# A change to a kernel

A Trainium2 kernel in raw Bass. Each change is traced through the code before it is run; then its result is given, and at the end why.

## The inputs

From the reference program:

~~~python
kernel_name = 'mk_macaron_d2_jaxref_r8_6f1f97'
~~~

The reference program's inputs, by name, type and shape:

~~~text
L0_attn_x: float32 [2, 512, 256]
L0_attn_w_qkv: float32 [256, 768]
L0_attn_w_out: float32 [256, 256]
L0_attn_ln_scale: float32 [16]
L0_attn_ln_bias: float32 [16]
L0_ffn_weight: float32 [256, 256]
L0_ffn_lora_A: float32 [8, 16, 256]
L0_ffn_lora_B: float32 [8, 256, 16]
L0_ffn_router_w: float32 [8, 256]
L1_attn_Wq: float32 [256, 256]
L1_attn_Wk: float32 [256, 256]
L1_attn_Wv: float32 [256, 256]
L1_attn_Wo: float32 [256, 256]
L1_attn_lambda_q1: float32 [8]
L1_attn_lambda_k1: float32 [8]
L1_attn_lambda_q2: float32 [8]
L1_attn_lambda_k2: float32 [8]
L1_attn_subln_weight: float32 [16]
L1_ffn_gate_w: float32 [32, 256]
L1_ffn_w1: float32 [32, 256, 176]
L1_ffn_w2: float32 [32, 176, 256]
L1_ffn_w3: float32 [32, 256, 176]
L1_ffn_sw1: float32 [256, 352]
L1_ffn_sw2: float32 [352, 256]
L1_ffn_sw3: float32 [256, 352]
~~~

## The kernel

This version passes the check below. Parts that the changes do not touch are left out, as marked.

~~~python
from contextlib import ExitStack
import concourse.bass as bass
from concourse import mybir
F32 = mybir.dt.float32
BF16 = mybir.dt.bfloat16
U32 = mybir.dt.uint32
ALU = mybir.AluOpType
ACT = mybir.ActivationFunctionType
AX_X = mybir.AxisListType.X
P = 128
B, N, D = 2, 512, 256
T = B * N // P
TB = N // P
C = D // P
# ... lines 15 to 18 left out
HD = 16
MU = 4
RUNS = [(0, 3, 0, 1), (3, 3, 0, 2), (6, 2, 0, 0)]
KPARTS = 5
LAMBDA_INIT = 0.8 - 0.6 * 2.718281828459045 ** (-0.3 * 12)
SCALE1 = 8.0 ** -0.5
# ... lines 25 to 32 left out
class Chain:
    def __init__(self, eng, sem):
        self.eng, self.sem, self.n = eng, sem, 0
    def link(self, ins):
        ins.then_inc(self.sem, 1)
        self.n += 1
        self.eng.wait_ge(self.sem, self.n)
def macaron_kernel(nc, d, out):
    ctx = ExitStack()
    with ctx:
        def sb(name, shape, dt=F32):
            return ctx.enter_context(nc.sbuf_tensor(name, shape, dt))
        def sem(name):
            return ctx.enter_context(nc.semaphore(name))
        parts = [nc.dram_tensor(f"parts{n}", [2, B, D // w, KPARTS, w, N], BF16, kind="Internal").ap()
                 for n, w in enumerate((HD, HD // 2))]
        xbuf = [nc.dram_tensor(f"xbuf{n}", [SLOTS, ROW], F32, kind="Internal").ap() for n in range(2)]
        y_dram = [nc.dram_tensor(f"y{n}", [B * N + 2 * P, D], F32, kind="Internal").ap() for n in range(2)]
        X = sb("X", [P, T, D])
        XN = sb("XN", [P, T, D])
        XT = sb("XT", [P, C, B * N])
        V = sb("V", [P, T, D])
# ... lines 55 to 61 left out
        stack_mem = sb("stack_mem", [P, 8192])
        e_mem = sb("e_mem", [P, 4096])
# ... lines 64 to 72 left out
        tok = sb("tok", [P, T])
        empty = sb("empty", [P, 2, ROW])
# ... lines 75 to 81 stand in the diff
        mv = sb("mv", [P, T, 2])
        rv = sb("rv", [P, T])
# ... lines 84 to 98 left out
        nm = sb("nm", [P, 2, TB, MU])
        nmr = sb("nmr", [P, TB, MU])
        one = sb("one", [P, 1])
        turn = sb("turn", [P, 1])
# ... lines 103 to 115 left out
        PS = ctx.enter_context(nc.psum_tensor("PS", [P, 8, 512], F32))
        KS = [stack_mem[:, 2048 * r:2048 * r + 1024].bitcast(BF16).rearrange("p (m t) -> p m t", m=MU) for r in range(4)]
        QS = [stack_mem[:, 2048 * r + 1024:2048 * r + 2048].bitcast(BF16).rearrange("p (m t) -> p m t", m=MU) for r in range(4)]
        E = [e_mem[:, 2048 * r:2048 * r + 2048].rearrange("p (m t) -> p m t", m=MU) for r in range(2)]
        Y4 = [stack_mem[:, 512 * r:512 * r + 512] for r in range(4)]
        SQ = [stack_mem[:, 2048 + 512 * r:2560 + 512 * r] for r in range(2)]
        R1 = [stack_mem[:, 3072 + 512 * r:3584 + 512 * r] for r in range(2)]
        xn_mem = XN[:, :, :].rearrange("p t d -> p (t d)")
        PT = [[mem.bitcast(BF16).rearrange("p (x t) -> p x t", x=4) for mem in three] for three in (
            (stack_mem[:, 4096:5120], stack_mem[:, 5120:6144], stack_mem[:, 6144:7168]),
# ... lines 126 to 132 stand in the diff
        ZF = e_mem[:, 2560:2560 + 512]
        Z = ZF.rearrange("p (t e r) -> p t e r", t=4, e=LE)
        at = [0]
# ... lines 136 to 138 left out
        SRC = [take(stack_mem, TOPK * ROW).rearrange("p (k r) -> p k r", k=TOPK) for _ in range(2)]
        at[0] = 0
# ... lines 141 to 144 left out
        at[0] = 0
# ... lines 146 to 152 left out
        at[0] = 0
        HE = [[take(e_mem, INTER) for _ in range(2)] for _ in range(2)]
        GE = [[take(e_mem, INTER) for _ in range(2)] for _ in range(2)]
        rms = stack_mem[:, 0:4 * P].rearrange("p (k h) -> p k h", k=4)
# ... lines 157 to 170 stand in the diff
        rms_in rms_var rms_rstd
        g_logits g_shift g_exp g_mask g_pos g_weight g_copy g_scatter0 g_scatter1
        s_h s_silu s_g s_gt_psum s_gt s_out s_y y_stored
        e_xb0 e_xb1 e_xb2 e_xb3 e_w20 e_w21 e_w22 e_w23 e_meta e_xbt_psum e_xbt e_h e_silu e_g e_gt_psum e_gt e_out e_ob y_added stack_pad pool_turn sw13_in u0_masked u0_rec u1_rec u1_diff sp_mid u1_sp a0_full""".split()
        S = {n: sem(n) for n in names}
        stk = [sem(f"stack_in{r}") for r in range(4)]
        block = ctx.enter_context(nc.Block())
        def bc(ap, shape, dim):
            return ap.unsqueeze(dim).broadcast_to(shape)
# ... lines 180 to 186 stand in the diff
            sp.dma_start(LB[:, :], d["lb"]).then_inc(S["ffw_in"], 16)
            for dst, src in ((rope_c, "rope_c"), (rope_s, "rope_s"), (empty, "empty")):
                sp.dma_start(dst[:, :, :], d[src]).then_inc(S["const_in"], 16)
            sp.dma_start(WA[:, :, :], d["wa0"]).then_inc(S["attn0_in"], 16)
            for j, name in enumerate(("ln_scale", "ln_bias")):
                sp.dma_start(lnsb[:, j:j + 1], bc(d[name], [P // HD, HD], 0)).then_inc(S["attn0_in"], 16)
            sp.dma_start(SW2[:, :, :], d["sw2"]).then_inc(S["shared_in"], 16)
# ... lines 194 to 200 stand in the diff
                    sp.dma_start(xbuf[n].rearrange("(e s p) r -> p e s r", s=2, p=P)[:, :, s, :],
                                 bc(empty[:, s, :], [P, NE, ROW], 1)).then_inc(S["init_rows"], 16)
                sp.dma_start(y_dram[n][B * N:, :].rearrange("(s p) d -> p s d", p=P), empty[:, :, 0:D])\
                    .then_inc(S["init_rows"], 16)
# ... lines 205 to 211 stand in the diff
                    for h in range(C):
                        maps = slice(h * (P // w), (h + 1) * (P // w))
# ... lines 214 to 228 stand in the diff
                        sp.wait_ge(S["e_meta"], n * NE + e - NB + 1)
                        sp.wait_ge(S["e_xbt_psum"], n * NE + e - NB + 1)
# ... lines 231 to 241 left out
                        load(NB * h + k, k)
            def store_tiles(n):
# ... lines 244 to 275 stand in the diff
            max_rows(15, 3)
            sp.wait_ge(S["wo_psum"], 8)
# ... lines 278 to 281 left out
            sp.dma_start(out.rearrange("b n d -> (b n) d"), y_dram[1][0:B * N, :]).then_inc(S["final_store"], 16)
            sp.wait_ge(S["final_store"], 16)
        @block.tensor
        def _(pe):
            mm = nc.tensor.matmul
            def transposes(turn, ready, value):
                for tt in range(4):
                    pe.wait_ge(ready, value(tt))
                    for c in range(C):
                        for h in range(2):
                            t = 2 * tt + h
                            o = c * 256 + h * P
                            last = nc.tensor.transpose(PS[:, tt, o:o + P], XN[:, t, c * P:(c + 1) * P], ident[:, :])
                    last.then_inc(S["xt_psum"], 1)
# ... lines 296 to 299 left out
            def ffn(n):
                ln_transposes(2 * n)
                for g in range(2):
                    if g:
                        pe.wait_ge(S["ff_done"], 2 * n + 1)
                    for i in range(4):
                        t = 4 * g + i
                        if i % 2 == 0:
                            pe.wait_ge(S["xt_ready"], 4 * LN_TURN[2 * n] + t // 2 + 1)
# ... lines 309 to 312 left out
                    pe.wait_ge(S["xt_ready"], 4 * LN_TURN[2 * n] + 4)
# ... lines 314 to 317 left out
                    for i in range(4):
                        last = mm(PS[:, 4 + i, 0:D], ZS[:, i * P:(i + 1) * P], LB[:, :],
                                  start=False, stop=True, skip_group_check=True)
# ... lines 321 to 327 stand in the diff
                    pe.wait_ge(S["xt_ready"], 4 * (2 + 4 * k) + tt + 1)
                    for h in range(2):
                        for c in range(C):
# ... lines 331 to 333 left out
            def attn0():
                ln_transposes(1)
                pe.wait_ge(S["attn0_in"], 48)
                for s in range(T + 3):
                    if s < T:
                        pe.wait_ge(S["xt_ready"], 4 + s // 2 + 1)
# ... lines 340 to 348 left out
                    if t >= 0:
                        pe.wait_ge(S["a0_norm"], t + 1)
                        pe.wait_ge(S["xt_ready"], 8)
# ... lines 352 to 356 left out
                        last.then_inc(S["sp_psum"], 1)
# ... lines 358 to 364 left out
                def turn_rows(u, b, fresh):
# ... lines 366 to 368 left out
                    for i in range(TB):
                        last = nc.tensor.transpose(PS[:, 6 + b, i * P:(i + 1) * P], OS[:, b, i * P:(i + 1) * P], ident[:, :])
# ... lines 371 to 377 stand in the diff
                                pe.wait_ge(S["u0_square"], 8 * u + 2 * j + hp - 1)
                            elif hp == 0:
                                pe.wait_ge(S["a0_full"], T)
                                pe.wait_ge(S["a0_rope"], T)
# ... lines 382 to 389 stand in the diff
                        if j >= 2:
                            if j == 2:
# ... lines 392 to 406 left out
            def route(n):
                ln_transposes(3 + 2 * n)
                pe.wait_ge(S["shared_in"], 32)
                pe.wait_ge(S["sw13_in"], 16 * (n + 1))
                pe.wait_ge(S["xt_ready"], 4 * LN_TURN[3 + 2 * n] + 4)
# ... lines 412 to 455 left out
            def experts(n):
# ... lines 457 to 504 left out
                pe.wait_ge(S["w13_in"], 64)
# ... lines 506 to 516 left out
            def attn1():
                ln_transposes(4)
                pe.wait_ge(S["attn1_in"], 16)
                pe.wait_ge(S["xt_ready"], 4 * 5 + 4)
                for r in range(8):
                    b, x, half = r // 4, r // 2 % 2, r % 2
                    if r >= 2:
                        pe.wait_ge(S["sp_rest"], T + r - 1)
# ... lines 525 to 527 left out
                    last.then_inc(S["sp_psum"], 1)
                for t in range(T):
                    if t >= 2:
                        pe.wait_ge(S["a1_v"], t - 1)
# ... lines 532 to 544 stand in the diff
                    if not first:
                        pe.wait_ge(S["u1_rows"], w - 2)
                    for i in range(TB):
                        last = nc.tensor.transpose(MT[:, i * P:(i + 1) * P], mp[:, i, :, :].rearrange("p c m -> p (c m)"),
# ... lines 549 to 555 stand in the diff
                    last.then_inc(S["u1_av"], 1)
# ... lines 557 to 561 left out
                def unit(i4, u4, first=False, last=False):
# ... lines 563 to 566 left out
                    for j in range(TB):
                        if j == 1 and not final:
                            turn_maxima(u + 1, first and u4 < 2)
                        if j == 2 and not (first and u4 == 0):
                            if final:
                                pe.wait_ge(S["u1_rows"], u - 1)
# ... lines 573 to 589 stand in the diff
                            av(u, u4 % 2, j - 1)
                        elif not (first and u4 == 0):
# ... lines 592 to 603 stand in the diff
                    for u4 in range(4):
                        unit(i4, u4)
# ... lines 606 to 611 left out
            pe.wait_ge(S["const_in"], 16 * 8)
            pe.wait_ge(S["pool_const"], 4)
            pe.wait_ge(S["ffw_in"], 32)
# ... lines 615 to 624 left out
        @block.vector
# ... lines 626 to 634 stand in the diff
                ch.link(last)
                ch.link(v.tensor_scalar(rv[:, :], mv[:, :, 1], EPS, None, ALU.add))
                v.reciprocal(rv[:, :], rv[:, :]).then_inc(S["ln_var"], 1)
                dve.wait_ge(S["ln_rstd"], n + 1)
                for t in range(T):
# ... lines 640 to 646 stand in the diff
                    dve.wait_ge(S["ff_psum"], q + 1)
                    ch.link(v.tensor_reduce(m4[:, :], logits, AX_X, ALU.max))
                    v.tensor_tensor(el[:, :, :], logits, bc(m4[:, :], [P, 4, LE], 2), ALU.subtract)\
# ... lines 650 to 663 left out
                    v.tensor_tensor(Z, PS[:, 4:8, D:D + LE * RANK].rearrange("p t (e r) -> p t e r", e=LE),
                                    bc(g4[:, :, :], [P, 4, LE, RANK], 3), ALU.mult).then_inc(S["ff_z"], 1)
                    dve.wait_ge(S["ff_out"], q + 1)
                    x4 = X[:, 4 * g:4 * g + 4, :]
# ... lines 668 to 680 stand in the diff
                for s in range(T + 3):
                    if s < T:
                        r, i = s % 2, s % TB
# ... lines 684 to 696 left out
                    if 0 <= t < T:
# ... lines 698 to 702 left out
                        v.tensor_scalar(hs2[:, r, :], hs1[:, r, :], 1.0 / HD, None, ALU.mult).then_inc(S["a0_mean"], 1)
# ... lines 704 to 785 left out
            def weights(n, t):
                src = SRC[t % 2]
# ... lines 788 to 795 left out
            def shared(n):
# ... lines 797 to 802 left out
                def add(t):
# ... lines 804 to 816 left out
            def experts(n):
                def turned(e, k, fresh=False):
# ... lines 819 to 821 left out
                    v.tensor_copy(XBT[k % 2], PS[:, k % 2, :].rearrange("p (c s) -> p c s", c=C)).then_inc(S["e_xbt"], 1)
# ... lines 823 to 842 left out
                        step(NB * h + k, k, h)
# ... lines 844 to 853 stand in the diff
                v.tensor_reduce(m4[:, 1:2], lam[:, :], AX_X, ALU.add).then_inc(S["lam_sum"], 1)
                dve.wait_ge(S["lam_exp"], 1)
                ch.link(v.scalar_tensor_tensor(lam[:, 0:1], lam[:, 2:3], -LAMBDA_INIT, lam[:, 1:2], ALU.add, ALU.subtract))
                ch.link(v.tensor_scalar(subw[:, :], subw[:, :], 1.0 - LAMBDA_INIT, None, ALU.mult))
# ... lines 858 to 873 stand in the diff
                    v.reciprocal(rec[:, b, :, :], ot[:, :, :, HD]).then_inc(S["u1_rec"], 1)
                    dve.wait_ge(S["u1_rec"], u + 1)
                    v.tensor_tensor(amap[:, :, :, :], ot[:, :, :, 0:HD], bc(rec[:, b, :, :], [P, TB, MU, HD], 3), ALU.mult)\
# ... lines 877 to 879 left out
                    v.scalar_tensor_tensor(XN[:, TB * b:TB * b + TB, bass.ds(g * 32, 32)]
                                           .rearrange("p i (h e) -> p i h e", h=2),
                                           two[:, :, :, 1, :], lam[:, 0:1], two[:, :, :, 0, :], ALU.mult, ALU.add)\
                        .then_inc(S["u1_diff"], 1)
                def unit(i4, u4, first=False, last=False):
                    u = 4 * i4 + u4
# ... lines 886 to 894 stand in the diff
                    maximum(1, 1, x, True)
                for u4 in range(4):
                    unit(0, u4, first=True)
                with dve.Fori(1, 3) as i4:
                    for u4 in range(4):
                        unit(i4, u4)
                for u4 in range(4):
# ... lines 902 to 916 stand in the diff
                v.reciprocal(rms[:, 0:2, :], rms[:, 0:2, :]).then_inc(S["rms_var"], 1)
                dve.wait_ge(S["rms_rstd"], 1)
# ... lines 919 to 929 stand in the diff
            route(0)
# ... lines 931 to 935 left out
            experts(1)
# ... lines 937 to 947 stand in the diff
                evacuate_xt(LN_TURN[n])
            def ffn(n):
                layer_norm(2 * n)
                for g in range(2):
                    q = 2 * n + g
                    act.wait_ge(S["ff_shift"], q + 1)
                    act_fn(ep[:, :, 0:LE], el[:, :, :], ACT.Exp).then_inc(S["ff_exp"], 1)
                    act.wait_ge(S["ff_zt_psum"], q + 1)
                    act_fn(ZS, PS[:, 0, :], ACT.Copy).then_inc(S["ff_zt"], 1)
            def split_high(q, dst, full):
                act_fn(dst, full, ACT.Copy).then_inc(S["sp_high"], 1)
            def split_mid(q, r, dst, n):
                act.wait_ge(S["sp_rest"], q + 1)
                act_fn(dst, R1[r].rearrange("p (x t) -> p x t", x=n), ACT.Copy).then_inc(S["sp_mid"], 1)
            def attn0():
                layer_norm(1)
                act.wait_ge(S["attn0_in"], 48)
                for s in range(T + 4):
                    if s < T:
                        act.wait_ge(S["a0_proj"], s + 1)
                        act_fn(V[:, s, :], PS[:, 5 + 2 * (s % 2), 0:D], ACT.Copy).then_inc(S["a0_v"], 1)
                    t = s - 3
                    if 0 <= t < T:
                        act.wait_ge(S["sp_psum"], t + 1)
                        if t >= 2:
                            act.wait_ge(S["sp_rest"], t - 1)
# ... lines 974 to 979 left out
                    if 0 <= t < T:
# ... lines 981 to 983 left out
                        act_fn(SQ[t % 2], Y4[t % 4], ACT.Square).then_inc(S["a0_square"], 1)
                    t = s - 2
                    if 0 <= t < T:
# ... lines 987 to 989 left out
                        act_fn(hs4[:, t % 2, :], hs3[:, t % 2, :], ACT.Sqrt).then_inc(S["a0_rstd"], 1)
# ... lines 991 to 993 left out
                def output(u, b, fresh):
                    act.wait_ge(S["u0_av"], 4 * u + 4)
                    if not fresh:
                        act.wait_ge(S["u0_ot"], u - 1)
                    act_fn(OS[:, b, :], PS[:, 4 + b, :], ACT.Copy).then_inc(S["u0_os"], 1)
# ... lines 999 to 1004 stand in the diff
                                act.wait_ge(S["u0_av"], 4 * u + j - 3)
                            act_fn(EJ[j][:, 2 * hp:2 * hp + 2, 0:N - j * P], PS[:, 2 * hp:2 * hp + 2, 0:N - j * P],
# ... lines 1007 to 1016 left out
            def route(n):
                layer_norm(3 + 2 * n)
                act.wait_ge(S["g_shift"], n + 1)
                act_fn(pe_[:, :, 0:NE], pe_[:, :, 0:NE], ACT.Exp).then_inc(S["g_exp"], 1)
            def shared(n):
                def copy_rows(t):
                    if t >= 2:
                        act.wait_ge(S[f"g_scatter{t % 2}"], (n * 4 + t // 2) * TOPK * 16)
                    act_fn(SRC[t % 2][:, :, 0:D], bc(XN[:, t, :], [P, TOPK, D], 1), ACT.Copy).then_inc(S["g_copy"], 1)
                def silu(t):
# ... lines 1027 to 1030 left out
                    act_fn(HSH[t % 2], PS[:, t % 2, 0:SI], ACT.Silu).then_inc(S["s_silu"], 1)
# ... lines 1032 to 1045 left out
            def experts(n):
# ... lines 1047 to 1059 left out
                def step(e, k, first=False):
                    before = k - 1 if k else NB - 1
                    for s in range(2):
# ... lines 1063 to 1065 left out
                        act_fn(HE[k % 2][s], PS[:, 2 + 2 * (k % 2) + s, 0:INTER], ACT.Silu).then_inc(S["e_silu"], 1)
# ... lines 1067 to 1078 left out
            def attn1():
                layer_norm(4)
                act.wait_ge(S["lam_sum"], 1)
                act_fn(lam[:, 1:3], m4[:, 0:2], ACT.Exp).then_inc(S["lam_exp"], 1)
                for r in range(9):
                    if r < 8:
                        act.wait_ge(S["sp_psum"], T + r + 1)
# ... lines 1086 to 1088 left out
                for t in range(T):
                    act.wait_ge(S["a1_v_psum"], t + 1)
                    act_fn(V[:, t, :], PS[:, 6 + t % 2, 0:D], ACT.Copy).then_inc(S["a1_v"], 1)
                def max_rows(w, first=False):
# ... lines 1093 to 1095 left out
                    act_fn(mr[:, :], MT, ACT.Copy).then_inc(S["u1_mr"], 1)
                def output(u, b, fresh=False):
                    act.wait_ge(S["u1_av"], 4 * u + 4)
                    if not fresh:
                        act.wait_ge(S["u1_ot"], u - 1)
                    act_fn(OS[:, b, :], PS[:, 6, :], ACT.Copy).then_inc(S["u1_os"], 1)
# ... lines 1102 to 1114 stand in the diff
                max_rows(0, True)
                for u4 in range(4):
                    unit(0, u4, first=True)
                with act.Fori(1, 3) as i4:
                    for u4 in range(4):
                        unit(i4, u4)
                for u4 in range(4):
                    unit(3, u4, last=True)
# ... lines 1123 to 1129 stand in the diff
            route(0)
            shared(0)
# ... lines 1132 to 1137 left out
        def _(pool):
# ... lines 1139 to 1145 left out
            pool.wait_ge(S["const_in"], 16 * 8)
# ... lines 1147 to 1150 left out
            p.memset(VA[:, :, :, :, HD:HD + 1], 1.0).then_inc(S["pool_const"], 4)
            def split_low(q, r, mid, low, n):
                pool.wait_ge(S["sp_mid"], q + 1)
                p.tensor_tensor(low, R1[r].rearrange("p (x t) -> p x t", x=n), mid, ALU.subtract).then_inc(S["sp_parts"], 1)
            def attn0():
                for s in range(T + 4):
                    if s < T:
                        r = s % 2
                        pool.wait_ge(S["a0_rope"], s + 1)
                        if s >= 4:
                            pool.wait_ge(S["sp_psum"], s - 3)
                        p.tensor_tensor(Y4[s % 4], RT1[r], RT2[r], ALU.add).then_inc(S["a0_sum"], 1)
# ... lines 1163 to 1172 left out
                def unit(g, b, first=False):
# ... lines 1174 to 1176 left out
                    src = V[:, TB * b:TB * b + TB, bass.ds(g * (MU * HD), MU * HD)].rearrange("p i (m e) -> p i m e", m=MU)
                    p.tensor_tensor(VA[:, b, :, :, 0:HD], src, one[:, :].unsqueeze(2).unsqueeze(3)
                                    .broadcast_to([P, TB, MU, HD]), ALU.mult).then_inc(S["u0_va"], 1)
                    for j in range(TB):
                        pool.wait_ge(S["u0_square"], 8 * u + 2 * j + 2)
                        diag = EJ[j][:, :, 0:P]
                        p.tensor_tensor(diag, diag, bc(mask[:, :], [P, MU, P], 1), ALU.mult).then_inc(S["u0_masked"], 1)
# ... lines 1184 to 1197 left out
            def experts(n):
                def add(e, k, first=False):
# ... lines 1200 to 1204 left out
                    p.tensor_tensor(turn[:, :], one[:, :], one[:, :], ALU.mult).then_inc(S["pool_turn"], 1)
                    for s in range(2):
                        p.indirect_dma_start(y_dram[n], bass.IndirectOffsetOnAxis(ap=meta_i[:, k, s:s + 1], axis=0),
                                             OB[k][:, s, :], None, bounds_check=B * N + 2 * P - 1, oob_is_err=True,
                                             compute_op=ALU.add).then_inc(S["y_added"], 16)
# ... lines 1210 to 1212 left out
                with pool.Fori(1, NE // NB) as h:
                    for k in range(NB):
                        add(NB * h + k, k)
            def attn1():
# ... lines 1217 to 1222 stand in the diff
                    src = V[:, TB * b:TB * b + TB, bass.ds(g * 32, 32)].rearrange("p i (m e) -> p i m e", m=2)
                    p.tensor_tensor(VA[:, b, :, 0:2, 0:HD], src, one[:, :].unsqueeze(2).unsqueeze(3).broadcast_to([P, TB, 2, HD]), ALU.mult).then_inc(S["u1_va"], 1)
                def split_maxima(w, par, first=False):
                    pool.wait_ge(S["u1_maxed"], 16 * w + 16)
# ... lines 1227 to 1229 left out
                    p.tensor_tensor(mp[:, :, 0, :], neg, bc(one[:, :], [P, TB, MU], 2), ALU.mult).then_inc(S["u1_sp"], 1)
# ... lines 1231 to 1233 left out
                    p.tensor_tensor(mp[:, :, 1, :], nmr[:, :, :], bc(one[:, :], [P, TB, MU], 2), ALU.mult).then_inc(S["u1_sp"], 1)
# ... lines 1235 to 1304 left out
~~~

## The check

Each version is built for the chip and then run in the instruction-level simulator with its race detector on. The run must end, and the outputs must be finite and agree with the reference within bounds. A version can fail by a data race, a semaphore race, a deadlock, NaN or inf, wrong values, a read of memory that it has not written, or a refusal by the build. The simulator fills memory that was never written with NaN and refuses most reads of bytes that still belong to an earlier tile.

## Change 1, to the kernel above

~~~diff
--- before.py
+++ after.py
@@ -75,7 +75,7 @@
         rope_c = sb("rope_c", [P, TB, HD])
         rope_s = sb("rope_s", [P, TB, HD])
         lnsb = sb("lnsb", [P, 2])
-        subw = sb("subw", [P, HD])
+        subw = sb("subw", [P, 1])
         lamv = sb("lamv", [P, 4, 8])
         lam = sb("lam", [P, 8])
         st = sb("st", [P, T, 6])
@@ -126,7 +126,7 @@
             (xn_mem[:, 0:1024], xn_mem[:, 1024:2048], e_mem[:, 2048:3072]))]
         FULL = [e_mem[:, 3072 + 512 * r:3584 + 512 * r] for r in range(2)]
         EJ = [mem.rearrange("p (m t) -> p m t", m=MU) for mem in
-              (e_mem[:, 0:2048], e_mem[:, 2048:4096], stack_mem[:, 4096:6144], stack_mem[:, 6144:8192])]
+              (stack_mem[:, 0:2048], stack_mem[:, 2048:4096], e_mem[:, 0:2048], e_mem[:, 2048:4096])]
         RT1 = [e_mem[:, 512 * r:512 * r + 512] for r in range(2)]
         RT2 = [e_mem[:, 1024 + 512 * r:1536 + 512 * r] for r in range(2)]
         ZS = e_mem[:, 2048:2048 + 512]
@@ -157,14 +157,16 @@
         POS = PS[:, 5, 0:T * NE].rearrange("p (t e) -> p t e", t=T)
         MT = PS[0:3 * MU, 7, 0:N // 2].bitcast(BF16)
         LOG = PS[:, 4, 0:T * NE].rearrange("p (t e) -> p t e", t=T)
-        STORED = 16 * B * C * (3 + KPARTS)
+        STORED = 16 * C * (3 + KPARTS)
         STACK = 16 * 2 * len(RUNS)
-        names = """x_in ffw_in attn0_in attn1_in shared_in w13_in const_in x_back lam_in
+        RING = [(start + x) % 3 for start in (0, 1, 2, 1) for x in range(16)]
+        LAST = [next(k for k in range(1, 8) if RING[y - k] == RING[y]) for y in range(64)]
+        names = """x_in0 x_in1 x_in2 x_in3 ffw_in attn0_in attn1_in shared_in w13_in const_in lam_in
         pool_const init_rows dve_self act_self pool_self final_store
         ln_var ln_rstd xn_ready xt_psum xt_ready
         ff_psum ff_shift ff_exp ff_z ff_zt_psum ff_zt ff_out ff_done
         a0_proj a0_v a0_rope a0_sum a0_mean a0_center a0_square a0_var a0_rstd a0_norm
-        sp_psum sp_high sp_rest sp_parts sp_stored
+        sp_psum sp_high sp_rest sp_parts sp_stored0 sp_stored1
         u0_scores u0_square u0_e u0_av u0_os u0_ot u0_rows u0_va
         att_ready wo_psum res_done
         a1_v_psum a1_v u1_max u1_maxed u1_split u1_mt u1_mr u1_mrow u1_scores u1_exp u1_av u1_os u1_ot u1_rows u1_va lam_sum lam_exp
@@ -180,7 +182,11 @@
         LN_TURN = [0, 1, 3, 4, 5, 7]
         @block.sync
         def _(sp):
-            sp.dma_start(X[:, :, :], d["x"].rearrange("(t p) d -> p t d", p=P)).then_inc(S["x_in"], 16)
+            def load_x(src):
+                for q in range(4):
+                    sp.dma_start(X[:, 2 * q:2 * q + 2, :], src[2 * P * q:2 * P * (q + 1), :].rearrange("(t p) d -> p t d", p=P))\
+                        .then_inc(S[f"x_in{q}"], 16)
+            load_x(d["x"])
             for dst, src in ((ident, "ident"), (mask, "mask"), (trif, "trif"), (slot0, "slot0"), (tok, "tok")):
                 sp.dma_start(dst[:, :], d[src]).then_inc(S["const_in"], 16)
             sp.dma_start(WF[:, :, :], d["wf"]).then_inc(S["ffw_in"], 16)
@@ -194,7 +200,7 @@
             sp.dma_start(GW[:, :, :], d["gw"]).then_inc(S["shared_in"], 16)
             for j, name in enumerate(("lq1", "lk1", "lq2", "lk2")):
                 sp.dma_start(lamv[:, j, :], bc(d[name], [P, 8], 0)).then_inc(S["lam_in"], 16)
-            sp.dma_start(subw[:, :], bc(d["subln"], [P, HD], 0)).then_inc(S["lam_in"], 16)
+            sp.dma_start(subw[:, :], bc(d["subln"], [P // HD, HD], 0)).then_inc(S["lam_in"], 16)
             sp.wait_ge(S["const_in"], 16 * 8)
             for n in range(2):
                 for s in range(2):
@@ -205,7 +211,14 @@
             q = NE * C * 2 * INTER // 4
             for j in range(4):
                 sp.dma_start(W13[:, j * q:(j + 1) * q], d["w13"][:, j * q:(j + 1) * q]).then_inc(S["w13_in"], 16)
-            def store_parts(n):
+            def load_stack(n, slot, g, b):
+                w = parts[n].shape[4]
+                for first, count, cq, ck in RUNS:
+                    for dst, x, c in ((QS, 0, cq), (KS, 1, ck)):
+                        src = parts[n][x, b, bass.ds(g * MU, MU), c:c + count, :, :]
+                        sp.dma_start(dst[slot][w * first:w * (first + count), :, :],
+                                     src.rearrange("m c i t -> (c i) m t")).then_inc(stk[slot], 16)
+            def first_stacks(n, units):
                 w = parts[n].shape[4]
                 for b in range(B):
                     sp.wait_ge(S["sp_parts"], T * n + 4 * (b + 1))
@@ -214,15 +227,10 @@
                         for x in range(2):
                             for slot in range(KPARTS if x else 3):
                                 sp.dma_start(parts[n][x, b, maps, slot, :, :], PT[b][slot % 3][:, 2 * x + h, :])\
-                                    .then_inc(S["sp_stored"], 16)
-                sp.wait_ge(S["sp_stored"], STORED * (n + 1))
-            def load_stack(n, slot, g, b):
-                w = parts[n].shape[4]
-                for first, count, cq, ck in RUNS:
-                    for dst, x, c in ((QS, 0, cq), (KS, 1, ck)):
-                        src = parts[n][x, b, bass.ds(g * MU, MU), c:c + count, :, :]
-                        sp.dma_start(dst[slot][w * first:w * (first + count), :, :],
-                                     src.rearrange("m c i t -> (c i) m t")).then_inc(stk[slot], 16)
+                                    .then_inc(S[f"sp_stored{b}"], 16)
+                    sp.wait_ge(S[f"sp_stored{b}"], STORED * (n + 1))
+                    for slot, g in units[b]:
+                        load_stack(n, slot, g, b)
             def experts(n):
                 def load(e, k, first=False):
                     if not (first and n == 0):
@@ -244,32 +252,27 @@
                 for t in range(T):
                     sp.wait_ge(S["s_y"], n * T + t + 1)
                     sp.dma_start(y_dram[n][t * P:(t + 1) * P, :], X[:, t, :]).then_inc(S["y_stored"], 16)
-            store_parts(0)
-            load_stack(0, 0, 0, 0)
-            load_stack(0, 1, 0, 1)
+            first_stacks(0, [[(2, 0)], [(3, 0)]])
             with sp.Fori(1, 4) as g:
                 for b in range(B):
                     sp.wait_ge(S["u0_scores"], 16 * g + 8 * b - 8)
-                    load_stack(0, b, g, b)
+                    load_stack(0, 2 + b, g, b)
             sp.wait_ge(S["wo_psum"], 4)
             sp.dma_start(SW13, d["sw13"]).then_inc(S["sw13_in"], 16)
             sp.dma_start(WA[:, :, :], d["wa1"]).then_inc(S["attn1_in"], 16)
             store_tiles(0)
             experts(0)
             sp.wait_ge(S["y_added"], 16 * 2 * NE)
-            sp.dma_start(X[:, :, :], y_dram[0][0:B * N, :].rearrange("(t p) d -> p t d", p=P))\
-                .then_inc(S["x_back"], 16)
-            store_parts(1)
+            load_x(y_dram[0])
             def max_rows(u, slot):
                 sp.wait_ge(S["u1_mr"], u + 1)
                 sp.dma_start(QS[slot][64:67, :, :], mr[:, :]).then_inc(S["u1_mrow"], 16)
-            for u in range(4):
-                load_stack(1, u, u // 2, u % 2)
+            first_stacks(1, [[(0, 0), (2, 1)], [(1, 0), (3, 1)]])
             max_rows(0, 0)
             max_rows(1, 1)
             with sp.Fori(0, 3) as i:
                 for r in range(4):
-                    sp.wait_ge(S["u1_scores"], 32 * i + 8 * r + 8)
+                    sp.wait_ge(S["u1_scores"], 64 * i + 16 * r + 16)
                     load_stack(1, r, 2 * i + 2 + r // 2, r % 2)
                     max_rows(4 * i + r + 2, (r + 2) % 4)
             max_rows(14, 2)
@@ -321,7 +324,7 @@
                     last.then_inc(S["ff_out"], 1)
             def attention_out(k):
                 if k:
-                    transposes(6, S["att_ready"], lambda tt: 1)
+                    transposes(6, S["att_ready"], lambda tt: tt + 1)
                 else:
                     transposes(2, S["u0_rows"], lambda tt: 8)
                 for tt in range(4):
@@ -371,7 +374,7 @@
                     last.then_inc(S["u0_ot"], 1)
                 def unit(g, b, first=False):
                     u = 2 * g + b
-                    pe.wait_ge(stk[b], STACK * (g + 1))
+                    pe.wait_ge(stk[2 + b], STACK * (g + 1))
                     for j in range(TB):
                         for hp in range(2):
                             if not (first and b == 0 and j == 0):
@@ -382,8 +385,8 @@
                                 pe.wait_ge(S["a0_v"], T)
                             for k in range(2):
                                 m = 2 * hp + k
-                                last = mm(PS[:, 2 * hp + k, 0:N - j * P], KS[b][:, m, j * P:(j + 1) * P],
-                                          QS[b][:, m, j * P:N], start=True, stop=True)
+                                last = mm(PS[:, 2 * hp + k, 0:N - j * P], KS[2 + b][:, m, j * P:(j + 1) * P],
+                                          QS[2 + b][:, m, j * P:N], start=True, stop=True)
                             last.then_inc(S["u0_scores"], 1)
                         if j == 3 and not (first and b == 0):
                             turn_rows(u - 1, 1 - b, first)
@@ -532,13 +535,14 @@
                     for c in range(C):
                         last = mm(PS[:, 6 + t % 2, 0:D], xt(c, t), WA[:, c, 2 * D:3 * D], start=(c == 0), stop=(c == C - 1))
                     last.then_inc(S["a1_v_psum"], 1)
-                def row_scores(w, slot, i4, x, fresh=False):
+                def row_scores(w, slot, i4, x, start=False):
                     i, m = x // MU, x % MU
                     if x == 0:
-                        pe.wait_ge(stk[slot], STACK * ((4 if slot < 2 else 0) + i4 + 1))
-                    if not fresh:
-                        pe.wait_ge(S["u1_maxed"], 16 * w + x - 1)
-                    mm(PS[:, 4 + x % 2, :], QS[slot][0:64, m, i * P:(i + 1) * P], KS[slot][0:64, m, :],
+                        pe.wait_ge(stk[slot], STACK * ((4 if slot >= 2 else 0) + i4 + 1))
+                    y = 16 * slot + x
+                    if not (start and y < LAST[y]):
+                        pe.wait_ge(S["u1_maxed"], 16 * w + x - LAST[y] + 1)
+                    mm(PS[:, 3 + RING[y], :], QS[slot][0:64, m, i * P:(i + 1) * P], KS[slot][0:64, m, :],
                        start=True, stop=True).then_inc(S["u1_max"], 1)
                 def turn_maxima(w, first=False):
                     pe.wait_ge(S["u1_split"], w + 1)
@@ -549,7 +553,7 @@
                                                    identb[:, :])
                     last.then_inc(S["u1_mt"], 1)
                 def av(u, b, j):
-                    pe.wait_ge(S["u1_exp"], 8 * u + 2 * j + 2)
+                    pe.wait_ge(S["u1_exp"], 16 * u + 4 * j + 4)
                     for m in range(MU):
                         last = mm(PS[32 * m:32 * m + 32, 6, :], VA[:, b, j, m // 2, :], E[j % 2][:, m, :],
                                   start=(j == 0), stop=(j == TB - 1), skip_group_check=True)
@@ -573,17 +577,14 @@
                             else:
                                 pe.wait_ge(S["u1_mr"], u + 2)
                             turn_rows(u - 1, (u4 + 1) % 2)
-                        for hp in range(2):
-                            if not (first and u4 == 0 and j == 0):
-                                pe.wait_ge(S["u1_exp"], 8 * u + 2 * j + hp - 1)
-                            for k in range(2):
-                                m = 2 * hp + k
-                                mm_ = mm(PS[:, 2 * hp + k, :], KS[u4][0:67, m, j * P:(j + 1) * P], QS[u4][0:67, m, :],
-                                         start=True, stop=True)
-                            mm_.then_inc(S["u1_scores"], 1)
+                        for m in range(MU):
+                            y = 16 * u4 + 4 * j + m
+                            if not (first and y < LAST[y]):
+                                pe.wait_ge(S["u1_exp"], 16 * u + 4 * j + m - LAST[y] + 1)
+                            mm(PS[:, RING[y], :], KS[u4][0:67, m, j * P:(j + 1) * P], QS[u4][0:67, m, :],
+                               start=True, stop=True).then_inc(S["u1_scores"], 1)
                             if not (last and u4 > 1):
-                                for k in range(2):
-                                    row_scores(u + 2, (u4 + 2) % 4, i4 + (u4 + 2) // 4, 4 * j + 2 * hp + k)
+                                row_scores(u + 2, (u4 + 2) % 4, i4 + (u4 + 2) // 4, 4 * j + m)
                         if j:
                             if j == 1 and not (first and u4 == 0):
                                 pe.wait_ge(S["u1_os"], u)
@@ -592,12 +593,12 @@
                             av(u - 1, (u4 + 1) % 2, 3)
                 pe.wait_ge(S["sp_rest"], T + 8)
                 pe.wait_ge(S["a1_v"], T)
-                pe.wait_ge(S["stack_pad"], 1)
                 for x in range(16):
-                    row_scores(0, 0, 0, x, x < 2)
+                    row_scores(0, 0, 0, x, True)
                 turn_maxima(0, True)
                 for x in range(16):
-                    row_scores(1, 1, 0, x)
+                    row_scores(1, 1, 0, x, True)
+                pe.wait_ge(S["stack_pad"], 1)
                 for u4 in range(4):
                     unit(0, u4, first=True)
                 with pe.Fori(1, 3) as i4:
@@ -626,9 +627,15 @@
         def _(dve):
             ch = Chain(dve, S["dve_self"])
             v = nc.vector
-            def layer_norm(n):
-                for t in range(T):
+            def stats(q):
+                for t in (2 * q, 2 * q + 1):
                     last = v.bn_stats(st[:, t, :], X[:, t, :])
+                return last
+            def layer_norm(n, loaded=0):
+                for q in range(0 if loaded else 3, 4):
+                    if loaded:
+                        dve.wait_ge(S[f"x_in{q}"], 16 * loaded)
+                    last = stats(q)
                 ch.link(last)
                 for t in range(T):
                     last = v.bn_aggr(mv[:, t, :], st[:, t, :])
@@ -640,7 +647,9 @@
                     v.tensor_scalar(XN[:, t, :], X[:, t, :], mv[:, t, 0:1], rstd[:, t:t + 1],
                                     ALU.subtract, ALU.mult).then_inc(S["xn_ready"], 1)
             def ffn(n):
-                layer_norm(2 * n)
+                layer_norm(2 * n, 0 if n else 1)
+                if n == 0:
+                    dve.wait_ge(S["pool_const"], 4)
                 for g in range(2):
                     q = 2 * n + g
                     logits = PS[:, 4:8, D + LE * RANK:FW]
@@ -668,13 +677,18 @@
                     ins = v.scalar_tensor_tensor(x4, PS[:, 4:8, 0:D], 0.5, x4, ALU.mult, ALU.add)
                     ins.then_inc(S["ff_done"], 1)
                     dve.wait_ge(S["ff_done"], q + 1)
+                    for pair in range(2 * g, 2 * g + 2 - g):
+                        stats(pair)
             def attention_out(k):
                 for tt in range(4):
                     dve.wait_ge(S["wo_psum"], 4 * k + tt + 1)
                     x2 = X[:, 2 * tt:2 * tt + 2, :]
-                    last = v.tensor_tensor(x2, PS[:, 4 + tt, :].rearrange("p (t d) -> p t d", t=2), x2, ALU.add)
-                last.then_inc(S["res_done"], 1)
-                dve.wait_ge(S["res_done"], k + 1)
+                    v.tensor_tensor(x2, PS[:, 4 + tt, :].rearrange("p (t d) -> p t d", t=2), x2, ALU.add)\
+                        .then_inc(S["res_done"], 1)
+                    if tt:
+                        dve.wait_ge(S["res_done"], 4 * k + tt)
+                        stats(tt - 1)
+                dve.wait_ge(S["res_done"], 4 * k + 4)
             def attn0():
                 layer_norm(1)
                 dve.wait_ge(S["const_in"], 16 * 8)
@@ -844,10 +858,8 @@
                 for k in range(NB):
                     step(NE - NB + k, k, NE // NB - 1, last=True)
             def attn1():
-                dve.wait_ge(S["x_back"], 16)
-                layer_norm(4)
+                layer_norm(4, 2)
                 dve.wait_ge(S["lam_in"], 80)
-                l4 = lamv[:, :, :].rearrange("p (a b) e -> p a b e", b=2)
                 ch.link(v.tensor_tensor(lam[:, :], lamv[:, 0, :], lamv[:, 1, :], ALU.mult))
                 ch.link(v.tensor_reduce(m4[:, 0:1], lam[:, :], AX_X, ALU.add))
                 ch.link(v.tensor_tensor(lam[:, :], lamv[:, 2, :], lamv[:, 3, :], ALU.mult))
@@ -858,16 +870,26 @@
                 for r in range(8):
                     x = r % 4
                     rest(T + r, r % 2, PS[:, 4 + r % 2:5 + r % 2, :], PT[r // 4][0][:, x:x + 1, :], 1)
-                dve.wait_ge(S["sp_stored"], 2 * STORED)
-                for r in range(4):
-                    last = v.memset(KS[r][64:96, :, :], 1.0)
-                last.then_inc(S["stack_pad"], 1)
-                def maximum(w, par, x, fresh=False):
+                def maximum(w, slot, x, fresh=False):
                     if x == 0 and not fresh:
                         dve.wait_ge(S["u1_split"], w - 1)
                     dve.wait_ge(S["u1_max"], 16 * w + x + 1)
-                    v.tensor_reduce(nm[:, par, x // MU, x % MU:x % MU + 1], PS[:, 4 + x % 2, :], AX_X, ALU.max, negate=True)\
-                        .then_inc(S["u1_maxed"], 1)
+                    v.tensor_reduce(nm[:, slot % 2, x // MU, x % MU:x % MU + 1], PS[:, 3 + RING[16 * slot + x], :],
+                                    AX_X, ALU.max, negate=True).then_inc(S["u1_maxed"], 1)
+                def squares(b, g0, g1):
+                    t0, t1, h0, h1 = TB * b, TB * b + TB, 2 * g0, 2 * g1
+                    x = XN[:, t0:t1, h0 * HD:h1 * HD]
+                    size = TB * (h1 - h0) * HD
+                    a, b_ = (stack_mem[:, o:o + size].rearrange("p (t d) -> p t d", t=TB) for o in (512, 1536))
+                    ch.link(v.tensor_scalar(a, x, 4e18, -4e18, ALU.min, ALU.max))
+                    v.tensor_tensor(a, a, a, ALU.mult)
+                    ch.link(v.tensor_scalar(b_, x, 2.0 ** -40, 1e18, ALU.mult, ALU.min))
+                    ch.link(v.tensor_scalar(b_, b_, -1e18, None, ALU.max))
+                    ch.link(v.tensor_tensor(b_, b_, b_, ALU.mult))
+                    for k, sq in enumerate((a, b_)):
+                        last = v.tensor_reduce(rms[:, k, :].rearrange("p (t h) -> p t h", t=T)[:, t0:t1, h0:h1],
+                                               sq.rearrange("p t (h e) -> p t h e", e=HD), AX_X, ALU.add)
+                    ch.link(last)
                 def rows(u, b, g):
                     dve.wait_ge(S["u1_ot"], u + 1)
                     ot = PS[:, 7, :].rearrange("p (i m e) -> p i m e", i=TB, m=MU)
@@ -886,9 +908,12 @@
                     for j in range(TB):
                         if not (last and u4 > 1):
                             for k in range(4):
-                                maximum(u + 2, u4 % 2, 4 * j + k)
+                                maximum(u + 2, (u4 + 2) % 4, 4 * j + k)
                         if j == 2 and not (first and u4 == 0):
                             rows(u - 1, (u4 + 1) % 2, 2 * i4 + (u4 - 1) // 2)
+                            if last and u4 > 1:
+                                dve.wait_ge(S["u1_diff"], u)
+                                squares(*((1, 0, 7) if u4 == 2 else (0, 0, 8)))
                 for x in range(16):
                     maximum(0, 0, x, True)
                 for x in range(16):
@@ -902,15 +927,8 @@
                     unit(3, u4, last=True)
                 rows(15, 1, 7)
                 dve.wait_ge(S["u1_diff"], 16)
+                squares(1, 7, 8)
                 flat = XN[:, :, :].rearrange("p t d -> p (t d)")
-                a, b_ = e_mem[:, 0:2048], e_mem[:, 2048:4096]
-                v.tensor_scalar(a, flat, 4e18, -4e18, ALU.min, ALU.max)
-                ch.link(v.tensor_scalar(b_, flat, 2.0 ** -40, 1e18, ALU.mult, ALU.min))
-                ch.link(v.tensor_scalar(b_, b_, -1e18, None, ALU.max))
-                v.tensor_tensor(a, a, a, ALU.mult)
-                ch.link(v.tensor_tensor(b_, b_, b_, ALU.mult))
-                v.tensor_reduce(rms[:, 0, :], a.rearrange("p (h e) -> p h e", e=HD), AX_X, ALU.add)
-                ch.link(v.tensor_reduce(rms[:, 1, :], b_.rearrange("p (h e) -> p h e", e=HD), AX_X, ALU.add))
                 v.tensor_scalar(rms[:, 2, :], rms[:, 1, :], 3.4028235e38 * 2.0 ** -80, None, ALU.is_le)
                 v.tensor_scalar(rms[:, 0, :], rms[:, 0, :], 1.0 / HD, EPS, ALU.mult, ALU.add)
                 ch.link(v.tensor_scalar(rms[:, 1, :], rms[:, 1, :], 1.0 / HD, 1e-30, ALU.mult, ALU.add))
@@ -919,11 +937,11 @@
                 ch.link(v.scalar_tensor_tensor(rms[:, 3, :], rms[:, 1, :], 2.0 ** -40, rms[:, 0, :], ALU.mult, ALU.min))
                 ch.link(v.tensor_tensor(rms[:, 3, :], rms[:, 3, :], rms[:, 2, :], ALU.mult))
                 x3 = flat.rearrange("p (h e) -> p h e", e=HD)
-                ch.link(v.tensor_tensor(x3, x3, bc(rms[:, 3, :], [P, P, HD], 2), ALU.mult))
-                v.tensor_tensor(x3, x3, bc(subw[:, :], [P, P, HD], 1), ALU.mult).then_inc(S["att_ready"], 1)
+                for q in range(4):
+                    h = slice(32 * q, 32 * q + 32)
+                    v.tensor_tensor(x3[:, h, :], x3[:, h, :], bc(rms[:, 3, h], [P, 32, HD], 2), ALU.mult)\
+                        .then_inc(S["att_ready"], 1)
                 attention_out(1)
-            dve.wait_ge(S["x_in"], 16)
-            dve.wait_ge(S["pool_const"], 4)
             ffn(0)
             attn0()
             ffn(1)
@@ -937,11 +955,11 @@
         @block.scalar
         def _(act):
             act_fn = nc.scalar.activation
-            def evacuate_xt(turn):
+            def evacuate_xt(turn, scale=1.0):
                 for tt in range(4):
                     act.wait_ge(S["xt_psum"], 4 * turn + tt + 1)
-                    act_fn(XT[:, :, tt * 256:(tt + 1) * 256], PS[:, tt, :].rearrange("p (c t) -> p c t", c=C), ACT.Copy)\
-                        .then_inc(S["xt_ready"], 1)
+                    act_fn(XT[:, :, tt * 256:(tt + 1) * 256], PS[:, tt, :].rearrange("p (c t) -> p c t", c=C), ACT.Copy,
+                           scale=scale).then_inc(S["xt_ready"], 1)
             def layer_norm(n):
                 act.wait_ge(S["ln_var"], n + 1)
                 act_fn(rstd[:, :], rv[:, :], ACT.Sqrt).then_inc(S["ln_rstd"], 1)
@@ -999,6 +1017,10 @@
                 def unit(g, b, first=False):
                     u = 2 * g + b
                     for j in range(TB):
+                        if first and b == 0 and j == 1:
+                            act.wait_ge(S["sp_parts"], T)
+                        if first and b == 0 and j == 3:
+                            act.wait_ge(S["sp_stored1"], STORED)
                         for hp in range(2):
                             act.wait_ge(S["u0_scores"], 8 * u + 2 * j + hp + 1)
                             if not (first and b == 0):
@@ -1102,13 +1124,13 @@
                 def unit(i4, u4, first=False, last=False):
                     u = 4 * i4 + u4
                     for j in range(TB):
-                        for hp in range(2):
-                            act.wait_ge(S["u1_scores"], 8 * u + 2 * j + hp + 1)
-                            if not (first and u4 == 0 and j < 2):
-                                act.wait_ge(S["u1_av"], 4 * u + j - 1)
-                            act_fn(E[j % 2][:, 2 * hp:2 * hp + 2, :], PS[:, 2 * hp:2 * hp + 2, :], ACT.Exp, scale=SCALE1)\
+                        if not (first and u4 == 0 and j < 2):
+                            act.wait_ge(S["u1_av"], 4 * u + j - 1)
+                        for m in range(MU):
+                            act.wait_ge(S["u1_scores"], 16 * u + 4 * j + m + 1)
+                            act_fn(E[j % 2][:, m, :], PS[:, RING[16 * u4 + 4 * j + m], :], ACT.Exp, scale=SCALE1)\
                                 .then_inc(S["u1_exp"], 1)
-                            if j == 1 and hp == 0 and not (last and u4 == 3):
+                            if j == 1 and m == 1 and not (last and u4 == 3):
                                 max_rows(u + 1)
                         if j == 0 and not (first and u4 == 0):
                             output(u - 1, (u4 + 1) % 2, first and u4 <= 2)
@@ -1123,7 +1145,7 @@
                 output(15, 1)
                 act.wait_ge(S["rms_var"], 1)
                 act_fn(rms[:, 0:2, :], rms[:, 0:2, :], ACT.Sqrt).then_inc(S["rms_rstd"], 1)
-                evacuate_xt(6)
+                evacuate_xt(6, subw[:, 0:1])
             ffn(0)
             attn0()
             ffn(1)
@@ -1217,6 +1239,13 @@
                 for r in range(8):
                     x = r % 4
                     split_low(T + r, r % 2, PT[r // 4][1][:, x:x + 1, :], PT[r // 4][2][:, x:x + 1, :], 1)
+                pool.wait_ge(S["sp_parts"], 2 * T)
+                for r in range(4):
+                    if r == 2:
+                        pool.wait_ge(S["sp_stored0"], 2 * STORED)
+                    last = p.memset(KS[r][64:96, :, :], 1.0)
+                last.then_inc(S["stack_pad"], 1)
+                pool.wait_ge(S["stack_pad"], 1)
                 def stage_v(u, b, g, fresh):
                     if not fresh:
                         pool.wait_ge(S["u1_av"], 4 * u - 4)
~~~

### Trace

**Step 1, hunks in order.**
- `subw` becomes [P,1].
- `EJ` swaps memory: EJ[0..1] take stack_mem 0:4096, EJ[2..3] take e_mem.
- `STORED` is 16·2·8 = 256 per b. RING and LAST are new, and the semaphores become x_in0..3 and sp_stored0/1.
- X is loaded in quarters; `subw` is loaded in the `lnsb` form.
- `first_stacks` replaces `store_parts`. attn0 uses slots 2 and 3, and the u1_scores waits double.
- PE: att_ready is tt+1, stk[2+b], ring banks 0..2 for scores and 3..5 for row maxima, stack_pad waited later.
- DVE: stats run early, res_done counts per tt, `squares` uses stack_mem, att_ready is quartered.
- ACT: Copy with a scale, two new waits, exp per map. Pool: the memset of KS rows 64:96.

**Step 2, stores and stacks in attn0.** Per b, h(2) × (3+5) gives 16 DMAs, so 256 = STORED. At b=0, slot 2 writes stack_mem 4096:6144, which is PT[0][0..1]. `sp.wait_ge(S[f"sp_stored{b}"], STORED * (n + 1))` precedes that load. Slot 3 writes 6144:8192, covering PT[0][2], also stored by then. Y4, SQ and R1 end at 4096, so neither load touches live split scratch.

**Step 3, can unit 0 overwrite scratch of the split?** EJ[0] is stack_mem 0:2048, all of Y4. PE waits a0_full T before the scores. ACT has itself waited `sp_psum` t+1 up to T in its attn0 loop, and pool reuses Y4 on the same semaphore. The a0_full producer is left out, but the ACT wait already stands. EJ[1] covers SQ and R1; before j=1 ACT waits sp_parts ≥ 8, after the last `split_low` read of R1. EJ[2] covers RT1/RT2, older still. EJ[3] covers PT[1][2] and FULL; j=3 waits sp_stored1 ≥ 256. Each overlay has its wait.

**Step 4, XN during overlap.** PT[1][0..1] lie in XN while unit 0 may run. Rows of unit 0 are written only after its last av, thus after the j=3 Square and ACT's sp_stored1 wait. Unit 1 needs stk[3], issued after the same store. The reload for g=1,b=0 waits u0_scores 8, g=3,b=1 waits 48; both name the last reading unit of that slot. stk[2] ends at 4·96, matching the `4 if slot >= 2` offset in attn1.

**Step 5, stacks in attn1.** first_stacks(1) at b=0 waits sp_parts 12 and sp_stored0 512, then loads slot 0 (0:2048) and slot 2 (PT[0] memory). R1 at 3072:4096 is still live, but slot 1 loads only after sp_parts 16. Slots 0,1,2,3 receive (g,b) = (0,0),(0,1),(1,0),(1,1), the unit order. The reload at i=0,r=0 waits 16, at i=1,r=2 waits 112, at i=2,r=3 waits 192; each equals 16(u+1).

**Step 6, the pad.** Pool writes KS[r] partitions 64:96; stack loads write 0:64, and row scores read 0:64. KS[2] and KS[3] overlap PT[0], and `if r == 2` waits sp_stored0 512. The earlier wait for sp_parts 16 covers pool and DVE readers. The Trainium skill (GPSIMD Engine Reference) warns that Pool cores are not mutually ordered, but each core keeps its own order and the increment waits for all cores. PE waits stack_pad before unit 0. Pool waits nothing here that PE produces later, so no cycle forms.

**Step 7, ring.** Slots start 0,1,2,1 and end 0,1,2,1. At y=48 bank 1 was last used at y=46: LAST 2. y=49 gives 2; y=50 (bank 0) finds y=45, LAST 5. At wrap, y=0 finds 62 (2), y=1 finds 63 (2), y=2 finds 61 (5). Negative Python indices serve these. At the start y=0,1,2 skip; y=3 waits count 1. Slot 1, x=0 waits 16−3+1 = 14, the reader of x=13. DVE reads `3 + RING[16 * slot + x]` with the same slot; ACT reads the same score bank. No bank is shared by writer and live reader.

**Step 8, could the finer interleaving deadlock?** In unit u, exp j=0 needs u1_av 4u−1, from PE's j=3 of u−1. PE's four j=0 scores need exp at most 16u+1, then av(u−1,3) releases exp j=1. `turn_maxima(u+1)` precedes j=1 scores; ACT's max_rows follows m=1; PE's j=2 waits u1_mr u+2. DVE rows(u−1) follows maxima 8..11, which PE has issued after `turn_rows`. av waits 16u+4j+4, four exps per j. It progresses.

**Step 9, first PSUM use.** Row scores on banks 3..5 follow sp_rest T+8 and a1_v T; banks 0..3 of the transposes were evacuated under xt_ready. E[1] overlaps PT[1][2], but row_scores(1,...) needs stk[1], issued after sp_stored1.

**Step 10, statistics.** ffn leaves pairs 0,1 at g=0 and pair 2 at g=1; layer_norm adds pair 3 and links. attention_out does stats(0..2), each after res_done 4k+tt, then layer_norm does 3. The reload uses loaded=2, waiting x_in{q} 32 on all four. Every X change that a later layer_norm reads is followed by fresh statistics. Other users of res_done, if any, are in lines left out.

**Step 11, squares.** At u=14, j=2 rows(13,1,6) finishes b=1 groups 0..6; u1_diff ≥ 14, then squares(1,0,7), 896 wide, at 512 and 1536. At u=15, squares(0,0,8) reaches 2560, inside KS[1]. Are slots 0 and 1 dead? u1_ot 14 comes from PE after unit 13's scores, and remaining max rows go to slots 2 and 3. rms at 0:512 does not overlap. The final squares(1,7,8) fills the last heads. The a square has later linked DVE instructions before its reduce.

**Step 12, weight and transpose.** The new `subw` holds subln[p mod 16]; XT's partition is a feature within 128, so the head element is p mod 16. DVE's (1−λ) scaling precedes att_ready and reaches ACT through PE. The Trainium skill (ScalarE: Activation LUTs) permits a [128,1] scale operand. Quarter q covers heads 32q..32q+31, tiles 2q and 2q+1, which transpose tt=q reads.

**Step 13, weighing.** No fault was followed to an end. The riskiest new access is the Square into the former Y4/R1/PT memory while b=1 is still stored; `act.wait_ge(S["sp_parts"], T)` and `act.wait_ge(S["sp_stored1"], STORED)` close it, with ACT's sp_psum waits for Y4. Residual doubt is the Copy with a pointer scale and the omitted waits. The forecast is a pass.

Verdict before the run: it passes the check (chance of passing: 84 in 100).

### Result

The version passed the check.

## Why change 1 passed

A near version failed with a data race:

~~~text
RaceCondition: Serialization hazard (Pool instruction with Q7 core 4 writing SBUF partitions 64-79 then Pool instruction with Q7 core 0 writing SBUF partitions 64-79): the earlier instruction is Pool instruction #231 and engine Pool is only synchronized with Pool instructions through #229 when the current instruction issues; two Q7 cores both reading, or both writing, the same 16 SBUF partitions at the same time can corrupt data and hang the Pool engine (seen on trn2 hardware). Make the Pool engine wait for the earlier instruction's completion before it issues the current one.
Earlier instruction:
[cut]
~~~

From that version to this one:

~~~diff
--- before.py
+++ after.py
@@ -1240,4 +1240,5 @@
                     x = r % 4
                     split_low(T + r, r % 2, PT[r // 4][1][:, x:x + 1, :], PT[r // 4][2][:, x:x + 1, :], 1)
+                pool.wait_ge(S["sp_parts"], 2 * T)
                 for r in range(4):
                     if r == 2:
@@ -1245,4 +1246,5 @@
                     last = p.memset(KS[r][64:96, :, :], 1.0)
                 last.then_inc(S["stack_pad"], 1)
+                pool.wait_ge(S["stack_pad"], 1)
                 def stage_v(u, b, g, fresh):
                     if not fresh:
~~~

The easiest place to break is Pool's new pad. The last `split_low` writes `PT[1][2]` over 128 partitions from start 0, so Q7 core 4 has partitions 64-79. `p.memset(KS[r][64:96, :, :], 1.0)` starts at partition 64; counted from there, core 0 has 64-79. Different bytes do not help: the message's rule forbids two cores both writing the same 16 partitions at once. Program order orders each core only against itself.

`pool.wait_ge(S["sp_parts"], 2 * T)` makes Pool wait for 16 increments, the last carried by the final `split_low`, before the first memset. The near version lacked both this wait and the later one on `stack_pad`, and stopped with core 4 then core 0 on 64-79, synchronized only through #229 while #231 was outstanding. The message does not name the instructions; the last `split_low` and first memset are the likely pair. SP's own wait on `sp_parts` does not hold Pool.

The four memsets share a core map. After them, `pool.wait_ge(S["stack_pad"], 1)` separates the last memset from later Pool work with another start, such as `stage_v`. No run lacking only that wait is shown.

On a chip. No chip run of this version is shown, and a pass in the simulator leaves that open.

The trace in hindsight. The forecast was right, but step 6, which should have decided it, closed on the wrong reason. It says "each core keeps its own order and the increment waits for all cores"; that order gives no protection here, since 64-79 passes from core 4 to core 0. It credited the `sp_parts` 16 wait with covering readers of overlaid memory, not this write-write core hazard, and never treated Pool's own wait on `stack_pad`, only PE's. The other recounts hold: ring gaps 2, 2, 5, reload waits 16, 112, 192, and squares ending at 2560. The pass settles the Copy scale and omitted-wait doubts for the simulator only. Steps 3 and 10 leaned partly on left-out lines.

To carry over. When a Pool instruction on a partition slice starting above 0 is put beside full-height Pool instructions, map cores from each operand's start and check for a completion wait on both sides, even where the bytes are disjoint.
